# PSUM bank placement and hand-off signalling for the output-projection and gate transposes in a fused adaLN attention + MoE block

A Trainium2 kernel in raw Bass, reviewed for correctness before it was run.

## The reference

~~~python
import numpy as np
import jax
import jax.numpy as jnp
def _softmax(x, axis=-1):
    return jax.nn.softmax(x, axis=axis)
def _gelu(x):
    return jax.nn.gelu(x, approximate=True)
def _silu(x):
    return jax.nn.silu(x)
def _sigmoid(x):
    return jax.nn.sigmoid(x)
def _layernorm(x, axis=-1, eps=1e-05):
    m = jnp.mean(x, axis=axis, keepdims=True)
    v = jnp.var(x, axis=axis, keepdims=True)
    return (x - m) / jnp.sqrt(v + eps)
def _scatter_add(tgt, idx, src, axis=0):
    return tgt.at[idx].add(src)
def _segment_sum(src, seg, n):
    return jax.ops.segment_sum(src, seg, n)
kernel_name = 'mk_adaln_d1_jaxref_r8_92ca05'
def setup_inputs(seed: int=0):
    np.random.seed(seed)
    _w = jnp.asarray
    def _L0_attn_setup():
        import jax, jax.numpy as jnp
        import numpy as np
        D_MODEL = 128
        NUM_HEADS = 16
        HEAD_DIM = D_MODEL // NUM_HEADS
        key = jax.random.key(seed)
        ks = jax.random.split(key, 5)
        B, S = (1, 512)
        scale = 0.02
        return {'x': jax.random.normal(ks[0], (B, S, D_MODEL), dtype=jnp.float32), 'w_q': jax.random.normal(ks[1], (D_MODEL, D_MODEL), dtype=jnp.float32) * scale, 'w_k': jax.random.normal(ks[2], (D_MODEL, D_MODEL), dtype=jnp.float32) * scale, 'w_v': jax.random.normal(ks[3], (D_MODEL, D_MODEL), dtype=jnp.float32) * scale, 'w_o': jax.random.normal(ks[4], (D_MODEL, D_MODEL), dtype=jnp.float32) * scale}
    _L0_attn_in = _L0_attn_setup()
    def _L0_ffn_setup():
        import jax, jax.numpy as jnp
        import numpy as np
        SL, BS, HS, FF, E, TOPK = (256, 2, 128, 512, 8, 2)
        key = jax.random.key(seed)
        ks = jax.random.split(key, 6)
        T = SL * BS
        x = jax.random.normal(ks[0], (SL, BS, HS), jnp.float32)
        scores = jax.random.uniform(ks[1], (T, E), jnp.float32)
        expert_weights = jax.random.uniform(ks[2], (T, TOPK), jnp.float32)
        expert_indices = jax.random.randint(ks[3], (T, TOPK), 0, E, jnp.int32)
        w1 = jax.random.normal(ks[4], (E, HS, FF), jnp.float32) * (1.0 / np.sqrt(HS))
        w2 = jax.random.normal(ks[5], (E, FF, HS), jnp.float32) * (1.0 / np.sqrt(FF))
        bias = jnp.zeros((HS,), jnp.float32)
        return dict(x=x, scores=scores, expert_weights=expert_weights, expert_indices=expert_indices, w1=w1, w2=w2, bias=bias)
    _L0_ffn_in = _L0_ffn_setup()
    _L0_c = _w((lambda *s: np.random.randn(*s).astype(np.float32) * 0.05)(2, 128))
    _L0_wmod = _w((lambda *s: np.random.randn(*s).astype(np.float32) * 0.05)(128, 6 * 128) * 128 ** (-0.5))
    _d = {'L0_attn_x': _L0_attn_in['x'], 'L0_attn_w_q': _L0_attn_in['w_q'], 'L0_attn_w_k': _L0_attn_in['w_k'], 'L0_attn_w_v': _L0_attn_in['w_v'], 'L0_attn_w_o': _L0_attn_in['w_o'], 'L0_ffn_scores': _L0_ffn_in['scores'], 'L0_ffn_expert_weights': _L0_ffn_in['expert_weights'], 'L0_ffn_expert_indices': _L0_ffn_in['expert_indices'], 'L0_ffn_w1': _L0_ffn_in['w1'], 'L0_ffn_w2': _L0_ffn_in['w2'], 'L0_ffn_bias': _L0_ffn_in['bias'], 'L0_c': _L0_c, 'L0_wmod': _L0_wmod}
    _x0 = _d['L0_attn_x']
    _d['L0_attn_x'] = jax.random.normal(jax.random.fold_in(jax.random.key(seed), 1), (2, 1024, 128), dtype=_x0.dtype)
    del _x0
    return _d
def reference(L0_attn_x, L0_attn_w_q, L0_attn_w_k, L0_attn_w_v, L0_attn_w_o, L0_ffn_scores, L0_ffn_expert_weights, L0_ffn_expert_indices, L0_ffn_w1, L0_ffn_w2, L0_ffn_bias, L0_c, L0_wmod):
    def _L0_attn_ref(x, w_q, w_k, w_v, w_o):
        import jax, jax.numpy as jnp
        import numpy as np
        D_MODEL = 128
        NUM_HEADS = 16
        HEAD_DIM = D_MODEL // NUM_HEADS
        B, S, _ = x.shape
        q = x @ w_q.T
        k = x @ w_k.T
        v = x @ w_v.T
        q = q.reshape(B, S, NUM_HEADS, HEAD_DIM)
        k = k.reshape(B, S, NUM_HEADS, HEAD_DIM)
        v = v.reshape(B, S, NUM_HEADS, HEAD_DIM)
        scale = HEAD_DIM ** (-0.5)
        scores = jnp.einsum('bqhd,bkhd->bhqk', q, k) * scale
        weights = jax.nn.softmax(scores, axis=-1)
        out = jnp.einsum('bhqk,bkhd->bqhd', weights, v)
        concat = out.reshape(B, S, D_MODEL)
        return concat @ w_o.T
    def _L0_ffn_ref(x, scores, expert_weights, expert_indices, w1, w2, bias):
        import jax, jax.numpy as jnp
        import numpy as np
        SL, BS, HS, FF, E, TOPK = (256, 2, 128, 512, 8, 2)
        sl, bs, hs = x.shape
        n_exp = w1.shape[0]
        top_k = expert_indices.shape[-1]
        xf = x.reshape(-1, hs)
        flat_idx = expert_indices.reshape(-1)
        flat_w = expert_weights.reshape(-1)
        order = jnp.argsort(flat_idx)
        tok = order // top_k
        tokens_per_expert = jnp.bincount(flat_idx, length=n_exp).astype(jnp.int32)
        xs = xf[tok]
        h = jax.nn.gelu(jax.lax.ragged_dot(xs, w1, tokens_per_expert), approximate=False)
        ys = jax.lax.ragged_dot(h, w2, tokens_per_expert)
        ys = ys * flat_w[order][:, None]
        out = jnp.zeros_like(xf).at[tok].add(ys)
        return out.reshape(sl, bs, hs) + bias
    x = L0_attn_x
    mod = (_silu(L0_c) @ L0_wmod).reshape(L0_c.shape[0], 6, 1, -1)
    sa, ca, ga, sb, cb, gb = (mod[:, 0], mod[:, 1], mod[:, 2], mod[:, 3], mod[:, 4], mod[:, 5])
    ga = (2 * (ga >= 0) - 1) * jnp.maximum(jnp.abs(ga), 0.25)
    gb = (2 * (gb >= 0) - 1) * jnp.maximum(jnp.abs(gb), 0.25)
    h = _layernorm(x, axis=-1) * (1 + ca) + sa
    x = x + ga * _L0_attn_ref(h, L0_attn_w_q, L0_attn_w_k, L0_attn_w_v, L0_attn_w_o)
    h = _layernorm(x, axis=-1) * (1 + cb) + sb
    x = x + gb * _L0_ffn_ref(h, L0_ffn_scores, L0_ffn_expert_weights, L0_ffn_expert_indices, L0_ffn_w1, L0_ffn_w2, L0_ffn_bias)
    return x
_drawn_inputs = setup_inputs
def setup_inputs(seed=0):
    import zlib
    import numpy as np
    out = dict(_drawn_inputs(seed))
    spreads = {'L0_ffn_bias': (0.0, 0.317)}
    factors = {'L0_attn_w_q': 8.0, 'L0_attn_w_k': 8.0, 'L0_attn_w_v': 8.0, 'L0_attn_w_o': 8.0}
    for name, (base, spread) in spreads.items():
        noise = np.random.default_rng([zlib.crc32(name.encode()), seed]).standard_normal(out[name].shape)
        drawn = base * np.exp(spread * noise) if base else spread * noise
        out[name] = jnp.asarray(drawn.astype(out[name].dtype))
    for name, factor in factors.items():
        out[name] = (out[name] * factor).astype(out[name].dtype)
    return out
~~~

## The kernel before

This version failed with a data race:

~~~text
PsumBankConflict: PSUM bank conflict (core 0): Activation READ(ps) and the earlier PE WRITE(ps) both use PSUM bank 1, partitions 0-31, and nothing orders them: the earlier instruction is PE instruction #54 and engine Activation is only synchronized with PE instructions through #52. Two engines may not access one 2048-byte PSUM bank within the same 32-partition quadrant at the same time, reads included and whether or not their bytes overlap (here partitions 0-127 on PE and 0-127 on Activation): the bank is one single-ported RAM per partition and the hardware does not arbitrate. On trn2 the NEFF runs to completion and NRT reports TRAINIUM_NC_ERROR_TYPE_PSUM_COLLISION (NRT_EXEC_COMPLETED_WITH_ERR, code 1004), a colliding read can return corrupted data and a colliding Activation or DVE write is mostly dropped; measured for every pairing of a PE write, an Activation read or write and a DVE read or write in one block, clean across quadrants and across banks. Order the two with a semaphore wait, or put them on different banks. (neuron-cc's scheduler fences such pairs, in a pass concourse does not run; Tile serializes the accesses to each PSUM bank.)
Prior Instruction I-2534 :  PE Matmult out=[dt.float32@ps_set+896:[[4096, 128], [1, 128]]] in=[dt.float32@ident_set:[[128, 128], [1, 128]], dt.float32@wo_g_set+128:[[256, 128], [1, 128]]] start_tensor_calc=True stop_tensor_calc=True is_transpose=True tile_size=(128, 128) tile_position=(0, 0)  update:S[wo_turned]++1
[cut]
~~~

~~~python
from contextlib import ExitStack
import concourse.bass as bass
from concourse import mybir
F32 = mybir.dt.float32
BF16 = mybir.dt.bfloat16
I32 = mybir.dt.int32
ALU = mybir.AluOpType
ACT = mybir.ActivationFunctionType
AX = mybir.AxisListType
P = 128
EPS = 1e-5
def adaln_block(nc, x, w_q, w_k, w_v, w_o, expert_weights, expert_indices, w1, w2, bias, c, wmod, out):
    B, S, D = x.shape
    H, HD = 16, 8
    assert D == P and H * HD == D
    T = B * S
    NT = T // P
    TB = S // P
    CH = 512
    NCH = T // CH
    CT = CH // P
    E, _, FF = w1.shape
    FT, TOPK = expert_indices.shape
    assert FT == CH
    FB = FF // P
    PARTS = 3
    TERMS = 6
    ROWS = TERMS * HD
    MROWS = 2
    HG = 64
    QH = 4
    G = B * H // QH
    HALVES = S // CH
    U = G * HALVES
    SLOTS = 4
    KT = S // P
    VC = HD + 1
    SCALE = float(HD) ** -0.5
    XB = KT * QH
    MT = QH * CT
    PRING = 4
    ctx = ExitStack()
    with ctx:
        def sb(name, shape, dt=F32):
            return ctx.enter_context(nc.sbuf_tensor(name, shape, dt))
        def sem(name):
            return ctx.enter_context(nc.semaphore(name))
        q_rows = nc.dram_tensor("q_rows", [B * H, ROWS, S], BF16).ap()
        k_rows = nc.dram_tensor("k_rows", [B * H, ROWS, S], BF16).ap()
        gate_rows = nc.dram_tensor("gate_rows", [E, FT], F32).ap()
        x_sb = sb("x_sb", [P, NT, D])
        xn = sb("xn", [P, NT, D])
        h_t = sb("h_t", [P, T])
        w_nat = sb("w_nat", [P, 4, D])
        w_t = sb("w_t", [P, 3, D])
        wo_g = sb("wo_g", [P, B, D])
        wo_t = sb("wo_t", [P, B, D])
        wmod_sb = sb("wmod_sb", [P, 6 * D])
        c_sb = sb("c_sb", [B, D])
        c_t = sb("c_t", [P, 5, B])
        mod = sb("mod", [P, 6, B])
        sgn = sb("sgn", [P, 2, B])
        mag = sb("mag", [P, 2, B])
        bias_sb = sb("bias_sb", [P, 1])
        gbb = sb("gbb", [P, B])
        gbb_w = sb("gbb_w", [P, B, P])
        gbb_tok = sb("gbb_tok", [P, B, D])
        ident = sb("ident", [P, P])
        ident_b = sb("ident_b", [P, P], BF16)
        ones = sb("ones", [P, P])
        bn = sb("bn", [P, NT, 6])
        mv = sb("mv", [P, NT, 2])
        ve = sb("ve", [P, NT])
        sd = sb("sd", [P, NT])
        rs = sb("rs", [P, 4, NT])
        split = sb("split", [P, NCH, 2, PARTS, CH], BF16)
        resid = sb("resid", [P, 2, CH])
        v_all = sb("v_all", [P, G, KT, QH, VC])
        v_st = sb("v_st", [P, 2, KT, QH, VC])
        q_buf = [sb(f"q_buf{n}", [P, 2, CH], BF16) for n in range(SLOTS)]
        k_buf = [sb(f"k_buf{n}", [P, 2, S], BF16) for n in range(2)]
        negmax = sb("negmax", [P, 2, CT, 2])
        zeros = sb("zeros", [P, CT, 2])
        mparts = sb("mparts", [P, 2, CT, 2, MROWS], BF16)
        mrow_sb = [sb(f"mrow_sb{n}", [2 * MROWS, CH], BF16) for n in range(2)]
        probs = sb("probs", [P, PRING, QH, CH])
        o_sb = sb("o_sb", [P, CH])
        o_rec = sb("o_rec", [P, CT, QH])
        heads = sb("heads", [P, B, HALVES, CT, D])
        heads_t = sb("heads_t", [P, NCH, CH])
        idx_i = sb("idx_i", [P, CT, TOPK], I32)
        idx_f = sb("idx_f", [P, CT, TOPK])
        ew = sb("ew", [P, CT, TOPK])
        hit = sb("hit", [P, E, CT, TOPK])
        gate = sb("gate", [P, CT, E])
        gate_t = sb("gate_t", [E, FT])
        gate_b = sb("gate_b", [P, E, FT])
        h2_t = sb("h2_t", [P, FT])
        w1_sb = [sb(f"w1_sb{n}", [P, FF]) for n in range(2)]
        w2_sb = [sb(f"w2_sb{n}", [P, FB, D]) for n in range(2)]
        act = sb("act", [P, 2, FT])
        acg = sb("acg", [P, 2, FT])
        y_t = sb("y_t", [P, FT])
        res = sb("res", [P, NT, D])
        ps = ctx.enter_context(nc.psum_tensor("ps", [P, 8, 512], F32))
        row_scores = [ps[:, 0:2, :], ps[:, 2:4, :]]
        col_scores = [ps[:, 4, :], ps[:, 5, :]]
        acc = ps[:, 6, :]
        misc = ps[:, 7, :]
        names = ["c_in", "wts_in", "wmod_in", "small_in", "ident_made", "fills_made",
                 "w_turned", "w_turned_sb", "silu", "mod_mm", "mod_made", "gates_made", "wo_made", "wo_turned",
                 "wo_turned_sb", "stats", "var_ready", "sd_ready", "rstd", "xn_made", "xn_turned", "h_made",
                 "qk_mm", "v_mm", "part_high", "resid_made", "part_mid", "part_low", "v_made", "q_spilled",
                 "k_spilled", "v_staged", "gate_made", "gate_turned", "gate_t_sb", "gate_spilled", "gate_b_in",
                 "gbb_made", "gbb_mm", "gbb_tok_made", "x_biased",
                 "row_mm", "max_done", "max_split", "m_turned", "m_copied", "m_rows_a", "m_rows_b",
                 "col_mm", "exp_done", "value_mm", "acc_copied", "o_turned", "o_rec_made", "o_made",
                 "hd_turned", "hd_sb", "proj_mm", "x1_made", "st2", "var2", "sd2", "rstd2", "xn2", "xn2_turned", "h2_made",
                 "w1_in0", "w1_in1", "w2_in0", "w2_in1", "ff1_mm", "gelu_done", "gated", "ff2_mm", "y_sb", "y_turned",
                 "y_added", "stored"]
        s = {n: sem(n) for n in names}
        x_in = [sem(f"x_in{n}") for n in range(NCH)]
        q_in = [sem(f"q_in{n}") for n in range(SLOTS)]
        k_in = [sem(f"k_in{n}") for n in range(2)]
        block = ctx.enter_context(nc.Block())
        x_rows = x.rearrange("b (t p) d -> p (b t) d", p=P)
        out_rows = out.rearrange("b (t p) d -> p (b t) d", p=P)
        q_write = q_rows.rearrange("(b h) (d t) n -> b (h d) t n", b=B, t=TERMS)
        k_write = k_rows.rearrange("(b h) (d t) n -> b (h d) t n", b=B, t=TERMS)
        def load_q(eng, buf, g, half):
            for par in range(2):
                src = q_rows.rearrange("(g r two) w n -> g two w r n", r=2, two=2)[g, par][:, :, half * CH:(half + 1) * CH]
                eng.dma_start(q_buf[buf][HG * par:HG * par + ROWS, :, :], src).then_inc(q_in[buf], 16)
        def load_k(eng, buf, g):
            for par in range(2):
                src = k_rows.rearrange("(g r two) w n -> g two w r n", r=2, two=2)[g, par]
                eng.dma_start(k_buf[buf][HG * par:HG * par + ROWS, :, :], src).then_inc(k_in[buf], 16)
        def stage_values(eng, buf, g):
            eng.dma_start(v_st[:, buf, :, :, :], v_all[:, g, :, :, :]).then_inc(s["v_staged"], 16)
        def send_max_rows(eng, v_next, buf, pair):
            eng.wait_ge(s["m_copied"], 2 * v_next - 1 + pair)
            for par in range(2):
                eng.dma_start(q_buf[buf][HG * par + ROWS:HG * par + ROWS + MROWS, pair, :],
                              mrow_sb[pair][MROWS * par:MROWS * par + MROWS, :]).then_inc(
                                  s["m_rows_b" if pair else "m_rows_a"], 16)
        @block.sync
        def _(sp):
            for n in range(NCH):
                sp.dma_start(x_sb[:, n * CT:(n + 1) * CT, :], x_rows[:, n * CT:(n + 1) * CT, :]).then_inc(x_in[n], 16)
                if n == 0:
                    sp.dma_start(wmod_sb[:, :], wmod).then_inc(s["wmod_in"], 16)
            ew_v = expert_weights.rearrange("(t p) k -> p t k", p=P)
            ei_v = expert_indices.rearrange("(t p) k -> p t k", p=P)
            sp.dma_start(ew[:, :, :], ew_v).then_inc(s["small_in"], 16)
            sp.dma_start(idx_i[:, :, :], ei_v).then_inc(s["small_in"], 16)
            for n in range(NCH):
                b, at = n // HALVES, (n % HALVES) * CH
                sp.wait_ge(s["part_high"], 2 * n + 2)
                sp.wait_ge(s["part_mid"], 2 * n + 2)
                sp.wait_ge(s["part_low"], 2 * n + 2)
                t = 0
                for k in (3, 2, 1):
                    sp.dma_start(q_write[b][:, t:t + k, at:at + CH], split[:, n, 0, 0:k, :]).then_inc(s["q_spilled"], 16)
                    t += k
                t = 0
                for part, k in enumerate((3, 2, 1)):
                    sp.dma_start(k_write[b][:, t:t + k, at:at + CH],
                                 split[:, n, 1, part:part + 1, :].to_broadcast([P, k, CH])).then_inc(s["k_spilled"], 16)
                    t += k
            sp.wait_ge(s["q_spilled"], 48 * NCH)
            sp.wait_ge(s["k_spilled"], 48 * NCH)
            sp.wait_ge(s["fills_made"], 6)
            load_k(sp, 0, 0)
            load_q(sp, 0, 0, 0)
            load_q(sp, 1, 0, 1)
            load_k(sp, 1, 1)
            load_q(sp, 2, 1, 0)
            load_q(sp, 3, 1, 1)
            sp.wait_ge(s["v_made"], NT)
            stage_values(sp, 0, 0)
            stage_values(sp, 1, 1)
            sp.wait_ge(s["gate_t_sb"], CT)
            sp.dma_start(gate_rows[:, :], gate_t[:, :]).then_inc(s["gate_spilled"], 16)
            sp.wait_ge(s["gate_spilled"], 16)
            sp.dma_start(gate_b[:, :, :], gate_rows.rearrange("(o e) t -> o e t", o=1).to_broadcast([P, E, FT])).then_inc(s["gate_b_in"], 16)
            send_max_rows(sp, 1, 0, 0)
            send_max_rows(sp, 1, 0, 1)
            def slots(i, last):
                for t in range(SLOTS):
                    u = i * SLOTS + t
                    if not (last and t == SLOTS - 1):
                        send_max_rows(sp, u + 2, (t + 1) % SLOTS, 0)
                        send_max_rows(sp, u + 2, (t + 1) % SLOTS, 1)
                    if not last:
                        sp.wait_ge(s["col_mm"], (u + 1) * XB)
                        load_q(sp, t, i * 2 + t // 2 + 2, t % 2)
                        if t % 2 == 1:
                            load_k(sp, t // 2, i * 2 + t // 2 + 2)
                            sp.wait_ge(s["value_mm"], PRING + KT * (u + 1))
                            stage_values(sp, t // 2, i * 2 + t // 2 + 2)
            with sp.Fori(0, U // SLOTS - 1) as i:
                slots(i, False)
            slots(U // SLOTS - 1, True)
            w1_v = w1.rearrange("e k f -> k e f")
            w2_v = w2.rearrange("e (b p) d -> p e b d", p=P)
            for n in range(2):
                sp.dma_start(w1_sb[n][:, :], w1_v[:, n, :]).then_inc(s[f"w1_in{n}"], 16)
                sp.dma_start(w2_sb[n][:, :, :], w2_v[:, n, :, :]).then_inc(s[f"w2_in{n}"], 16)
            for n in range(1, NCH):
                sp.wait_ge(s["x1_made"], (n + 1) * CT)
                sp.dma_start(out_rows[:, n * CT:(n + 1) * CT, :], res[:, n * CT:(n + 1) * CT, :]).then_inc(s["stored"], 16)
            with sp.Fori(0, E // 2 - 1) as i:
                for n in range(2):
                    sp.wait_ge(s["ff1_mm"], (i * 2 + n + 1) * FB)
                    sp.dma_start(w1_sb[n][:, :], w1_v[:, i * 2 + n + 2, :]).then_inc(s[f"w1_in{n}"], 16)
                    sp.wait_ge(s["ff2_mm"], (i * 2 + n + 1) * FB)
                    sp.dma_start(w2_sb[n][:, :, :], w2_v[:, i * 2 + n + 2, :, :]).then_inc(s[f"w2_in{n}"], 16)
            sp.wait_ge(s["y_added"], CT)
            sp.dma_start(out_rows[:, 0:CT, :], res[:, 0:CT, :]).then_inc(s["stored"], 16)
            sp.wait_ge(s["stored"], 16 * NCH)
        @block.gpsimd
        def _(pool):
            pool.memset(ident[:, :], 0.0).then_inc(s["fills_made"], 1)
            pool.wait_ge(s["fills_made"], 1)
            pool.affine_select(out=ident[:, :], in_=ident[:, :], compare_op=ALU.not_equal, fill=1.0, base=0,
                               pattern=[[-1, P]], channel_multiplier=1).then_inc(s["ident_made"], 1)
            pool.wait_ge(s["ident_made"], 1)
            pool.tensor_copy(ident_b[:, :], ident[:, :]).then_inc(s["ident_made"], 1)
            pool.memset(ones[:, :], 1.0).then_inc(s["fills_made"], 1)
            pool.memset(v_all[:, :, :, :, :], 1.0).then_inc(s["fills_made"], 1)
            pool.memset(k_buf[0][:, :, :], 1.0).then_inc(s["fills_made"], 1)
            pool.memset(k_buf[1][:, :, :], 1.0).then_inc(s["fills_made"], 1)
            pool.memset(zeros[:, :, :], 0.0).then_inc(s["fills_made"], 1)
            for n in range(2 * NCH):
                pool.wait_ge(s["part_mid"], n + 1)
                pool.tensor_tensor(split[:, n // 2, n % 2, 2, :], resid[:, n % 2, :], split[:, n // 2, n % 2, 1, :],
                                   ALU.subtract).then_inc(s["part_low"], 1)
            pool.wait_ge(s["gbb_tok_made"], 1)
            pool.wait_ge(s["xn_made"], NT)
            for n in range(CT, NT):
                pool.tensor_tensor(x_sb[:, n, :], x_sb[:, n, :], gbb_tok[:, n // TB, :], ALU.add).then_inc(s["x_biased"], 1)
            def split_max(v_next):
                for pair in range(2):
                    pool.wait_ge(s["max_done"], 2 + MT * (v_next - 1) + (pair + 1) * MT // 2)
                    pool.tensor_tensor(mparts[:, pair, :, :, 0], negmax[:, pair, :, :], zeros[:, :, :],
                                       ALU.add).then_inc(s["max_split"], 1)
                    pool.wait_ge(s["max_split"], 4 * v_next - 3 + 2 * pair)
                    pool.tensor_tensor(mparts[:, pair, :, :, 1], negmax[:, pair, :, :], mparts[:, pair, :, :, 0],
                                       ALU.subtract).then_inc(s["max_split"], 1)
            pool.wait_ge(s["fills_made"], 6)
            split_max(1)
            def slots(i, last):
                for t in range(SLOTS):
                    u = i * SLOTS + t
                    if not (last and t == SLOTS - 1):
                        split_max(u + 2)
            with pool.Fori(0, U // SLOTS - 1) as i:
                slots(i, False)
            slots(U // SLOTS - 1, True)
        @block.scalar
        def _(ac):
            ac.dma_start(c_sb[:, :], c).then_inc(s["c_in"], 16)
            for n, w in enumerate((w_q, w_k, w_v, w_o)):
                ac.dma_start(w_nat[:, n, :], w).then_inc(s["wts_in"], 16)
            ac.dma_start(bias_sb[:, :], bias.rearrange("(p o) -> p o", o=1)).then_inc(s["small_in"], 16)
            ac.wait_ge(s["w_turned"], 1)
            ac.activation(c_t[:, 0, :], ps[:, 0, 384:384 + B], ACT.Exp, scale=-1.0).then_inc(s["silu"], 1)
            ac.activation(w_t[:, :, :], ps[:, 0, 0:384].rearrange("p (n d) -> p n d", n=3), ACT.Copy).then_inc(s["w_turned_sb"], 1)
            for b in range(B):
                ac.wait_ge(s["var_ready"], b + 1)
                ac.activation(sd[:, b * TB:(b + 1) * TB], ve[:, b * TB:(b + 1) * TB], ACT.Sqrt).then_inc(s["sd_ready"], 1)
            ac.wait_ge(s["mod_made"], 2)
            for n in range(NCH):
                b = n // HALVES
                ac.wait_ge(s["xn_turned"], n + 1)
                ac.activation(h_t[:, n * CH:(n + 1) * CH], ps[:, 2 + n % 2, :], ACT.Identity,
                              bias=mod[:, 0, b:b + 1], scale=mod[:, 1, b:b + 1]).then_inc(s["h_made"], 1)
                for w in range(2):
                    ac.wait_ge(s["qk_mm"], 2 * n + w + 1)
                    ac.activation(split[:, n, w, 0, :], ps[:, 4 + w, :], ACT.Copy).then_inc(s["part_high"], 1)
                ac.wait_ge(s["fills_made"], 3)
                ac.wait_ge(s["v_mm"], n + 1)
                for t in range(CT):
                    tile = n * CT + t
                    ac.activation(v_all[:, (tile // TB) * (G // B):(tile // TB + 1) * (G // B), tile % TB, :, 0:HD],
                                  ps[:, 6, t * P:(t + 1) * P].rearrange("p (q j d) -> p q j d", q=G // B, j=QH),
                                  ACT.Copy).then_inc(s["v_made"], 1)
                for w in range(2):
                    ac.wait_ge(s["resid_made"], 2 * n + w + 1)
                    ac.activation(split[:, n, w, 1, :], resid[:, w, :], ACT.Copy).then_inc(s["part_mid"], 1)
            ac.wait_ge(s["gbb_made"], B + 1)
            ac.wait_ge(s["gbb_mm"], B)
            ac.activation(gbb_tok[:, :, :], ps[:, 1, 0:B * D].rearrange("p (b d) -> p b d", b=B), ACT.Copy).then_inc(s["gbb_tok_made"], 1)
            ac.wait_ge(s["wo_turned"], 1)
            ac.activation(wo_t[:, :, :], ps[:, 1, 256:256 + B * D].rearrange("p (b d) -> p b d", b=B), ACT.Copy).then_inc(s["exp_done"], 2)
            def copy_max(pair, v_next):
                ac.wait_ge(s["m_turned"], 2 * v_next - 1 + pair)
                ac.activation(mrow_sb[pair][:, :], misc_b[0:2 * MROWS, :], ACT.Copy).then_inc(s["m_copied"], 1)
            def copy_acc(u_next):
                ac.wait_ge(s["value_mm"], PRING + KT * u_next)
                ac.activation(o_sb[:, :], acc, ACT.Copy).then_inc(s["acc_copied"], 1)
            misc_b = misc.bitcast(BF16)[:, 0:CH]
            copy_max(0, 1)
            copy_max(1, 1)
            def slots(i, last):
                for t in range(SLOTS):
                    u = i * SLOTS + t
                    for n in range(XB):
                        kt, j = n // QH, n % QH
                        if j == 0:
                            ac.wait_ge(s["value_mm"], KT * u + kt + 1)
                        ac.wait_ge(s["col_mm"], XB * u + n + 1)
                        ac.activation(probs[:, kt % PRING, j, :], col_scores[n % 2], ACT.Exp,
                                      scale=SCALE).then_inc(s["exp_done"], 1)
                        if n == ACC_AFTER and t > 0:
                            copy_acc(u)
                        if not (last and t == SLOTS - 1):
                            if n == MA_AFTER + 1:
                                copy_max(0, u + 2)
                            if n == MB_AFTER + 1:
                                copy_max(1, u + 2)
                copy_acc((i + 1) * SLOTS)
            with ac.Fori(0, U // SLOTS - 1) as i:
                slots(i, False)
            slots(U // SLOTS - 1, True)
            for n in range(NCH):
                ac.wait_ge(s["hd_turned"], n + 1)
                ac.activation(heads_t[:, n, :], ps[:, 4 + n % 2, :], ACT.Copy).then_inc(s["hd_sb"], 1)
            ac.wait_ge(s["var2"], 1)
            ac.activation(sd[:, 0:CT], ve[:, 0:CT], ACT.Sqrt).then_inc(s["sd2"], 1)
            ac.wait_ge(s["xn2_turned"], 1)
            ac.activation(h2_t[:, :], ps[:, 6, :], ACT.Identity, bias=mod[:, 3, 0:1], scale=mod[:, 4, 0:1]).then_inc(s["h2_made"], 1)
            def gelus(i):
                for n in range(2 * FB):
                    g = i * 2 * FB + n
                    ac.wait_ge(s["ff1_mm"], g + 1)
                    ac.wait_ge(s["gated"], g + 1)
                    ac.activation(act[:, n % 2, :], ps[:, n % 2, :], ACT.Gelu).then_inc(s["gelu_done"], 1)
            with ac.Fori(0, E // 2) as i:
                gelus(i)
            ac.wait_ge(s["ff2_mm"], E * FB)
            ac.activation(y_t[:, :], ps[:, 2, :], ACT.Identity, bias=gbb[:, 0:1], scale=mod[:, 5, 0:1]).then_inc(s["y_sb"], 1)
        @block.vector
        def _(ve_):
            v = ve_
            def rstd_chain(a, b, ready_sem, ready, count, chain_sem):
                v.wait_ge(ready_sem, ready)
                v.reciprocal(rs[:, 0, a:b], sd[:, a:b]).then_inc(chain_sem, 1)
                v.wait_ge(chain_sem, count + 1)
                v.tensor_tensor(rs[:, 1, a:b], rs[:, 0, a:b], rs[:, 0, a:b], ALU.mult).then_inc(chain_sem, 1)
                v.wait_ge(chain_sem, count + 2)
                v.tensor_tensor(rs[:, 2, a:b], rs[:, 1, a:b], ve[:, a:b], ALU.mult).then_inc(chain_sem, 1)
                v.wait_ge(chain_sem, count + 3)
                v.tensor_scalar(rs[:, 1, a:b], rs[:, 2, a:b], -0.5, 1.5, ALU.mult, ALU.add).then_inc(chain_sem, 1)
                v.wait_ge(chain_sem, count + 4)
                v.tensor_tensor(rs[:, 3, a:b], rs[:, 0, a:b], rs[:, 1, a:b], ALU.mult).then_inc(chain_sem, 1)
                v.wait_ge(chain_sem, count + 5)
            v.wait_ge(s["silu"], 1)
            v.tensor_scalar(c_t[:, 1, :], c_t[:, 0, :], 1.0, None, ALU.add).then_inc(s["silu"], 1)
            v.wait_ge(s["silu"], 2)
            v.reciprocal(c_t[:, 2, :], c_t[:, 1, :]).then_inc(s["silu"], 1)
            v.wait_ge(s["silu"], 3)
            v.wait_ge(s["w_turned_sb"], 1)
            v.tensor_tensor(c_t[:, 3, :], ps[:, 0, 384:384 + B], c_t[:, 2, :], ALU.mult).then_inc(s["silu"], 1)
            v.wait_ge(s["mod_mm"], 1)
            v.tensor_copy(mod[:, :, :], ps[:, 1, 0:6 * B].rearrange("p (n b) -> p n b", n=6)).then_inc(s["mod_made"], 1)
            v.wait_ge(s["mod_made"], 1)
            v.tensor_scalar(mod[:, 1:5:3, :], mod[:, 1:5:3, :], 1.0, None, ALU.add).then_inc(s["mod_made"], 1)
            done = 0
            for b in range(B):
                for t in range(TB):
                    n = b * TB + t
                    if t % CT == 0:
                        v.wait_ge(x_in[n // CT], 16)
                    v.bn_stats(bn[:, n, :], x_sb[:, n, :]).then_inc(s["stats"], 1)
                    done += 1
                for t in range(TB):
                    n = b * TB + t
                    v.wait_ge(s["stats"], done - TB + t + 1)
                    v.bn_aggr(mv[:, n, :], bn[:, n, :]).then_inc(s["stats"], 1)
                done += TB
                v.wait_ge(s["stats"], done)
                v.tensor_scalar(ve[:, b * TB:(b + 1) * TB], mv[:, b * TB:(b + 1) * TB, 1], EPS, None, ALU.add).then_inc(s["var_ready"], 1)
                rstd_chain(b * TB, (b + 1) * TB, s["sd_ready"], b + 1, 5 * b, s["rstd"])
                for t in range(TB):
                    n = b * TB + t
                    v.tensor_scalar(xn[:, n, :], x_sb[:, n, :], mv[:, n, 0:1], rs[:, 3, n:n + 1],
                                    ALU.subtract, ALU.mult).then_inc(s["xn_made"], 1)
            v.tensor_scalar(sgn[:, :, :], mod[:, 2:6:3, :], 0.0, 2.0, ALU.is_ge, ALU.mult).then_inc(s["gates_made"], 1)
            v.scalar_tensor_tensor(out=mag[:, :, :], in0=mod[:, 2:6:3, :], scalar=-1.0, in1=mod[:, 2:6:3, :],
                                   op0=ALU.mult, op1=ALU.max).then_inc(s["gates_made"], 1)
            v.wait_ge(s["gates_made"], 2)
            v.tensor_scalar(mag[:, :, :], mag[:, :, :], 0.25, None, ALU.max).then_inc(s["gates_made"], 1)
            v.wait_ge(s["gates_made"], 3)
            v.scalar_tensor_tensor(out=mod[:, 2:6:3, :], in0=sgn[:, :, :], scalar=-1.0, in1=mag[:, :, :],
                                   op0=ALU.add, op1=ALU.mult).then_inc(s["gates_made"], 1)
            v.wait_ge(s["gates_made"], 4)
            v.wait_ge(s["wts_in"], 64)
            for b in range(B):
                v.tensor_scalar(wo_g[:, b, :], w_nat[:, 3, :], mod[:, 2, b:b + 1], None, ALU.mult).then_inc(s["wo_made"], 1)
            v.wait_ge(s["small_in"], 48)
            v.tensor_scalar(gbb[:, :], mod[:, 5, :], bias_sb[:, 0:1], None, ALU.mult).then_inc(s["gbb_made"], 1)
            v.wait_ge(s["gbb_made"], 1)
            v.wait_ge(s["fills_made"], 2)
            for b in range(B):
                v.tensor_scalar(gbb_w[:, b, :], ones[:, :], gbb[:, b:b + 1], None, ALU.mult).then_inc(s["gbb_made"], 1)
            for n in range(2 * NCH):
                v.wait_ge(s["part_high"], n + 1)
                if n >= 2:
                    v.wait_ge(s["part_low"], n - 1)
                v.tensor_tensor(resid[:, n % 2, :], ps[:, 4 + n % 2, :], split[:, n // 2, n % 2, 0, :],
                                ALU.subtract).then_inc(s["resid_made"], 1)
            v.tensor_copy(idx_f[:, :, :], idx_i[:, :, :]).then_inc(s["gate_made"], 1)
            v.wait_ge(s["gate_made"], 1)
            for e in range(E):
                v.scalar_tensor_tensor(out=hit[:, e, :, :], in0=idx_f[:, :, :], scalar=float(e), in1=ew[:, :, :],
                                       op0=ALU.is_equal, op1=ALU.mult).then_inc(s["gate_made"], 1)
            v.wait_ge(s["gate_made"], 1 + E)
            v.tensor_reduce(gate[:, :, :].rearrange("p t e -> p e t"), hit[:, :, :, :], AX.X, ALU.add).then_inc(s["gate_made"], 1)
            for t in range(CT):
                v.wait_ge(s["gate_turned"], t + 1)
                v.tensor_copy(gate_t[:, t * P:(t + 1) * P], ps[0:E, 0, t * P:(t + 1) * P]).then_inc(s["gate_t_sb"], 1)
            v.wait_ge(s["v_made"], NT)
            v.memset(acc, 0.0).then_inc(s["value_mm"], PRING)
            v.wait_ge(s["gate_t_sb"], CT)
            v.tensor_copy(o_rec[:, 0, 0:1], ones[:, 0:1]).then_inc(s["max_done"], 2)
            def row_max(v_next, m):
                v.wait_ge(s["row_mm"], MT * (v_next - 1) + m + 1)
                j, t = m // CT, m % CT
                v.tensor_reduce(negmax[:, j // 2, t, j % 2:j % 2 + 1], row_scores[m % 2].rearrange("p a k -> p (a k)"),
                                AX.X, ALU.max, negate=True).then_inc(s["max_done"], 1)
            def normalise(u_next, b, quad, half):
                o = misc.rearrange("p (t j w) -> p t j w", t=CT, j=QH)
                v.wait_ge(s["o_turned"], u_next)
                v.reciprocal(o_rec[:, :, :], o[:, :, :, HD]).then_inc(s["o_rec_made"], 1)
                v.wait_ge(s["o_rec_made"], u_next)
                v.tensor_tensor(heads[:, b, half, :, bass.ds(quad * QH * HD, QH * HD)].rearrange("p t (j d) -> p t j d", j=QH), o[:, :, :, 0:HD],
                                o_rec[:, :, :].rearrange("p t (j o) -> p t j o", o=1).to_broadcast([P, CT, QH, HD]),
                                ALU.mult).then_inc(s["o_made"], 1)
            for m in range(MT):
                row_max(1, m)
            def slots(i, last):
                for t in range(SLOTS):
                    u = i * SLOTS + t
                    for m in range(MT):
                        if not (last and t == SLOTS - 1):
                            row_max(u + 2, m)
                        if m == NORM_AFTER and t > 0:
                            normalise(u, i // 2, i % 2 * 2 + (t - 1) // 2, (t - 1) % 2)
                normalise((i + 1) * SLOTS, i // 2, i % 2 * 2 + 1, 1)
            with v.Fori(0, U // SLOTS - 1) as i:
                slots(i, False)
            slots(U // SLOTS - 1, True)
            for n in range(NCH):
                v.wait_ge(s["proj_mm"], n + 1)
                if n == 1:
                    v.wait_ge(s["x_biased"], NT - CT)
                for t in range(CT):
                    v.tensor_tensor(res[:, n * CT + t, :], ps[:, n % 2, t * P:(t + 1) * P], x_sb[:, n * CT + t, :],
                                    ALU.add).then_inc(s["x1_made"], 1)
                if n == 0:
                    for t in range(CT):
                        v.wait_ge(s["x1_made"], t + 1)
                        v.bn_stats(bn[:, t, :], res[:, t, :]).then_inc(s["st2"], 1)
                    for t in range(CT):
                        v.wait_ge(s["st2"], t + 1)
                        v.bn_aggr(mv[:, t, :], bn[:, t, :]).then_inc(s["st2"], 1)
                    v.wait_ge(s["st2"], 2 * CT)
                    v.tensor_scalar(ve[:, 0:CT], mv[:, 0:CT, 1], EPS, None, ALU.add).then_inc(s["var2"], 1)
                    rstd_chain(0, CT, s["sd2"], 1, 0, s["rstd2"])
                    for t in range(CT):
                        v.tensor_scalar(xn[:, t, :], res[:, t, :], mv[:, t, 0:1], rs[:, 3, t:t + 1],
                                        ALU.subtract, ALU.mult).then_inc(s["xn2"], 1)
            v.wait_ge(s["gate_b_in"], 16)
            v.tensor_copy(o_rec[:, 0, 0:1], ones[:, 0:1]).then_inc(s["gated"], 2)
            def gates(i):
                for n in range(2 * FB):
                    g = i * 2 * FB + n
                    v.wait_ge(s["gelu_done"], g + 1)
                    v.tensor_tensor(acg[:, n % 2, :], act[:, n % 2, :], gate_b[:, i * 2 + n // FB, :], ALU.mult).then_inc(s["gated"], 1)
            with v.Fori(0, E // 2) as i:
                gates(i)
            for t in range(CT):
                v.wait_ge(s["y_turned"], t + 1)
                v.tensor_tensor(res[:, t, :], ps[:, 3, t * P:(t + 1) * P], res[:, t, :], ALU.add).then_inc(s["y_added"], 1)
        @block.tensor
        def _(pe):
            pe.wait_ge(s["ident_made"], 2)
            pe.wait_ge(s["wts_in"], 64)
            pe.wait_ge(s["c_in"], 16)
            for n in range(3):
                pe.transpose(ps[:, 0, n * P:(n + 1) * P], w_nat[:, n, :], ident[:, :])
            pe.transpose(ps[:, 0, 384:384 + B], c_sb[:, :], ident[0:B, 0:B]).then_inc(s["w_turned"], 1)
            pe.wait_ge(s["silu"], 4)
            pe.wait_ge(s["wmod_in"], 16)
            for n in range(6):
                mm = pe.matmul(ps[:, 1, n * B:(n + 1) * B], wmod_sb[:, n * D:(n + 1) * D], c_t[:, 3, :], start=True, stop=True)
            mm.then_inc(s["mod_mm"], 1)
            pe.wait_ge(s["w_turned_sb"], 1)
            def turn_xn(n):
                for t in range(CT):
                    pe.wait_ge(s["xn_made"], n * CT + t + 1)
                    mm = pe.transpose(ps[:, 2 + n % 2, t * P:(t + 1) * P], xn[:, n * CT + t, :], ident[:, :])
                mm.then_inc(s["xn_turned"], 1)
            turn_xn(0)
            for n in range(NCH):
                if n + 1 < NCH:
                    if n >= 1:
                        pe.wait_ge(s["h_made"], n)
                    turn_xn(n + 1)
                pe.wait_ge(s["h_made"], n + 1)
                for w in range(2):
                    if n >= 1:
                        pe.wait_ge(s["resid_made"], 2 * n - 1 + w)
                    pe.matmul(ps[:, 4 + w, :], w_t[:, w, :], h_t[:, n * CH:(n + 1) * CH], start=True, stop=True).then_inc(s["qk_mm"], 1)
                if n >= 1:
                    pe.wait_ge(s["v_made"], n * CT)
                for t in range(CT):
                    mm = pe.matmul(ps[:, 6, t * P:(t + 1) * P], h_t[:, (n * CT + t) * P:(n * CT + t + 1) * P], w_t[:, 2, :],
                                   start=True, stop=True)
                mm.then_inc(s["v_mm"], 1)
            pe.wait_ge(s["gbb_made"], 1 + B)
            for b in range(B):
                pe.matmul(ps[:, 1, b * D:(b + 1) * D], gbb_w[:, b, :], ident[:, :], start=True, stop=True).then_inc(s["gbb_mm"], 1)
            pe.wait_ge(s["wo_made"], B)
            for b in range(B):
                mm = pe.transpose(ps[:, 1, 256 + b * D:256 + (b + 1) * D], wo_g[:, b, :], ident[:, :])
            mm.then_inc(s["wo_turned"], 1)
            pe.wait_ge(s["gate_made"], 2 + E)
            for t in range(CT):
                pe.transpose(ps[0:E, 0, t * P:(t + 1) * P], gate[:, t, :], ident[:, :]).then_inc(s["gate_turned"], 1)
            pe.wait_ge(s["exp_done"], 2)
            pe.wait_ge(s["h_made"], NCH)
            pe.wait_ge(s["value_mm"], PRING)
            misc_b = misc.bitcast(BF16)[:, 0:CH]
            def row_tile(v_next, buf, kbuf, m, first):
                j, t = m // CT, m % CT
                r = HG * (j % 2)
                if m == 0:
                    pe.wait_ge(*q_ready(v_next, buf))
                    if first is not None:
                        pe.wait_ge(k_in[kbuf], first)
                pe.wait_ge(s["max_done"], MT * (v_next - 1) + m + 1)
                for a in range(S // 512):
                    mm = pe.matmul(row_scores[m % 2][:, a, :], q_buf[buf][r:r + ROWS, j // 2, t * P:(t + 1) * P],
                                   k_buf[kbuf][r:r + ROWS, j // 2, a * 512:(a + 1) * 512], start=True, stop=True)
                mm.then_inc(s["row_mm"], 1)
            def turn_max(v_next, pair):
                pe.wait_ge(s["max_split"], 4 * v_next - 2 + 2 * pair)
                for t in range(CT):
                    mm = pe.transpose(misc_b[0:2 * MROWS, t * P:(t + 1) * P],
                                      mparts[:, pair, t, :, :].rearrange("p j w -> p (j w)"), ident_b[:, :])
                mm.then_inc(s["m_turned"], 1)
            def turn_out(u_next):
                pe.wait_ge(s["acc_copied"], u_next)
                for t in range(CT):
                    mm = pe.transpose(misc[:, t * P:(t + 1) * P], o_sb[:, t * P:(t + 1) * P], ident[:, :])
                mm.then_inc(s["o_turned"], 1)
            def q_ready(v_next, buf):
                return q_in[buf], q_count[0]
            q_count = [32]
            k_first = 32
            for m in range(MT):
                row_tile(1, 0, 0, m, k_first if m == 0 else None)
            turn_max(1, 0)
            pe.wait_ge(s["m_copied"], 1)
            turn_max(1, 1)
            def slots(i, last):
                for t in range(SLOTS):
                    u = i * SLOTS + t
                    more = not (last and t == SLOTS - 1)
                    nb = (t + 1) % SLOTS
                    q_count[0] = 32 * (i + 1) if t < SLOTS - 1 else 32 * (i + 2)
                    new_k = None
                    if nb % 2 == 0:
                        new_k = 32 * (i + 1) if t < SLOTS - 1 else 32 * (i + 2)
                    m = 0
                    for n in range(XB):
                        kt, j = n // QH, n % QH
                        r = HG * (j % 2)
                        if n == 0:
                            pe.wait_ge(s["m_rows_a"], 32 * (u + 1))
                        if n == 2:
                            pe.wait_ge(s["m_rows_b"], 32 * (u + 1))
                        pe.wait_ge(s["exp_done"], XB * u + n + 1)
                        pe.matmul(col_scores[n % 2], k_buf[t // 2][r:r + ROWS + MROWS, j // 2, kt * P:(kt + 1) * P],
                                  q_buf[t][r:r + ROWS + MROWS, j // 2, :], start=True, stop=True).then_inc(s["col_mm"], 1)
                        while more and m < MT and m * ROW_PACE <= n * 10:
                            row_tile(u + 2, nb, nb // 2, m, new_k)
                            m += 1
                        if n % QH == 1 and kt >= 1:
                            value_tile_at(u, t, i, kt - 1)
                        if n == TURN_OUT_AFTER and t > 0:
                            pe.wait_ge(s["m_copied"], 2 * (u + 1))
                            turn_out(u)
                        if more and n == MA_AFTER:
                            if t > 0:
                                pe.wait_ge(s["o_made"], u)
                            turn_max(u + 2, 0)
                        if more and n == MB_AFTER:
                            pe.wait_ge(s["m_copied"], 2 * (u + 1) + 1)
                            turn_max(u + 2, 1)
                    value_tile_at(u, t, i, KT - 1)
                    if t == SLOTS - 1:
                        if more:
                            pe.wait_ge(s["m_copied"], 2 * (u + 2))
                        turn_out(u + 1)
                        pe.wait_ge(s["o_made"], u + 1)
            def value_tile_at(u, t, i, kt):
                pe.wait_ge(s["exp_done"], 2 + XB * u + QH * (kt + 1))
                if kt == 0:
                    if t % 2 == 0:
                        pe.wait_ge(s["v_staged"], 16 * (i * 2 + t // 2 + 1))
                    if t > 0:
                        pe.wait_ge(s["acc_copied"], u)
                for j in range(QH):
                    mm = pe.matmul(acc[32 * j:32 * j + VC, :], v_st[:, t // 2, kt, j, :], probs[:, kt % PRING, j, :],
                                   start=(kt == 0), stop=(kt == KT - 1))
                mm.then_inc(s["value_mm"], 1)
            with pe.Fori(0, U // SLOTS - 1) as i:
                slots(i, False)
            slots(U // SLOTS - 1, True)
            def turn_heads(n):
                b, half = n // HALVES, n % HALVES
                if n >= 2:
                    pe.wait_ge(s["hd_sb"], n - 1)
                for t in range(CT):
                    mm = pe.transpose(ps[:, 4 + n % 2, t * P:(t + 1) * P], heads[:, b, half, t, :],
                                      ident[:, :])
                mm.then_inc(s["hd_turned"], 1)
            turn_heads(0)
            for n in range(NCH):
                if n + 1 < NCH:
                    turn_heads(n + 1)
                pe.wait_ge(s["hd_sb"], n + 1)
                if n >= 2:
                    pe.wait_ge(s["x1_made"], (n - 1) * CT)
                for t in range(CT):
                    mm = pe.matmul(ps[:, n % 2, t * P:(t + 1) * P], heads_t[:, n, t * P:(t + 1) * P], wo_t[:, n // HALVES, :],
                                   start=True, stop=True)
                mm.then_inc(s["proj_mm"], 1)
            for t in range(CT):
                pe.wait_ge(s["xn2"], t + 1)
                mm = pe.transpose(ps[:, 6, t * P:(t + 1) * P], xn[:, t, :], ident[:, :])
            mm.then_inc(s["xn2_turned"], 1)
            pe.wait_ge(s["h2_made"], 1)
            pe.wait_ge(s["x1_made"], NT)
            def ff1(i, n, count):
                if n % FB == 0:
                    pe.wait_ge(s[f"w1_in{n // FB}"], 16 * (i + 1))
                pe.matmul(ps[:, n % 2, :], w1_sb[n // FB][:, (n % FB) * P:(n % FB + 1) * P], h2_t[:, :],
                          start=True, stop=True).then_inc(s["ff1_mm"], 1)
            def ff2(i, n, start, stop):
                if n % FB == 0:
                    pe.wait_ge(s[f"w2_in{n // FB}"], 16 * (i + 1))
                pe.wait_ge(s["gated"], i * 2 * FB + n + 3)
                pe.matmul(ps[:, 2, :], w2_sb[n // FB][:, n % FB, :], acg[:, n % 2, :], start=start, stop=stop,
                          skip_group_check=True).then_inc(s["ff2_mm"], 1)
            def experts(i, first, last):
                for n in range(2 * FB):
                    if not (last and n == 2 * FB - 1):
                        if n + 1 < 2 * FB:
                            ff1(i, n + 1, None)
                        else:
                            ff1(i + 1, 0, None)
                    ff2(i, n, first and n == 0, last and n == 2 * FB - 1)
            ff1(0, 0, None)
            experts(0, True, False)
            with pe.Fori(1, E // 2 - 1) as i:
                experts(i, False, False)
            experts(E // 2 - 1, False, True)
            pe.wait_ge(s["y_sb"], 1)
            for t in range(CT):
                pe.transpose(ps[:, 3, t * P:(t + 1) * P], y_t[:, t * P:(t + 1) * P], ident[:, :]).then_inc(s["y_turned"], 1)
ACC_AFTER = 3
TURN_OUT_AFTER = 8
NORM_AFTER = 6
MA_AFTER = 18
MB_AFTER = 29
ROW_PACE = 16
_INS = ["L0_attn_x", "L0_attn_w_q", "L0_attn_w_k", "L0_attn_w_v", "L0_attn_w_o", "L0_ffn_expert_weights",
        "L0_ffn_expert_indices", "L0_ffn_w1", "L0_ffn_w2", "L0_ffn_bias", "L0_c", "L0_wmod"]
def kernel(**inputs):
    import numpy as _np
    import concourse.bacc as _bacc
    from concourse import mybir as _mybir
    from concourse.bass_utils import run_bass_kernel_spmd as _run
    nc = _bacc.Bacc("TRN2", target_bir_lowering=False, num_devices=1)
    arrays, args = {}, []
    for name in _INS:
        a = _np.ascontiguousarray(inputs[name])
        arrays[f"in_{name}_dram"] = a
        args.append(nc.dram_tensor(f"in_{name}_dram", a.shape, _mybir.dt.from_np(a.dtype), kind="ExternalInput").ap())
    out = nc.dram_tensor("out_dram", inputs["L0_attn_x"].shape, _mybir.dt.float32, kind="ExternalOutput").ap()
    adaln_block(nc, *args, out)
    r = _run(nc, [arrays], core_ids=[0])
    return r.results[0]["out_dram"]
~~~

## The change

The kernel computes one adaLN block (modulation, layernorm, 16-head attention, gated residual, then the expert FFN on the first 512 tokens), with hand-written semaphores across five engines. This revision keeps PE writes and evacuating reads off the same PSUM bank. The gated output-projection transposes move to bank 7, away from the gate-bias broadcast in bank 1. The four gate transposes signal once, after the last one, and Vector evacuates them in a single copy.

~~~diff
--- before.py
+++ after.py
@@ -178,9 +178,9 @@
             load_q(sp, 3, 1, 1)
             sp.wait_ge(s["v_made"], NT)
             stage_values(sp, 0, 0)
             stage_values(sp, 1, 1)
-            sp.wait_ge(s["gate_t_sb"], CT)
+            sp.wait_ge(s["gate_t_sb"], 1)
             sp.dma_start(gate_rows[:, :], gate_t[:, :]).then_inc(s["gate_spilled"], 16)
             sp.wait_ge(s["gate_spilled"], 16)
             sp.dma_start(gate_b[:, :, :], gate_rows.rearrange("(o e) t -> o e t", o=1).to_broadcast([P, E, FT])).then_inc(s["gate_b_in"], 16)
             send_max_rows(sp, 1, 0, 0)
@@ -291,9 +291,9 @@
             ac.wait_ge(s["gbb_made"], B + 1)
             ac.wait_ge(s["gbb_mm"], B)
             ac.activation(gbb_tok[:, :, :], ps[:, 1, 0:B * D].rearrange("p (b d) -> p b d", b=B), ACT.Copy).then_inc(s["gbb_tok_made"], 1)
             ac.wait_ge(s["wo_turned"], 1)
-            ac.activation(wo_t[:, :, :], ps[:, 1, 256:256 + B * D].rearrange("p (b d) -> p b d", b=B), ACT.Copy).then_inc(s["exp_done"], 2)
+            ac.activation(wo_t[:, :, :], ps[:, 7, 0:B * D].rearrange("p (b d) -> p b d", b=B), ACT.Copy).then_inc(s["exp_done"], 2)
             def copy_max(pair, v_next):
                 ac.wait_ge(s["m_turned"], 2 * v_next - 1 + pair)
                 ac.activation(mrow_sb[pair][:, :], misc_b[0:2 * MROWS, :], ACT.Copy).then_inc(s["m_copied"], 1)
             def copy_acc(u_next):
@@ -416,14 +416,13 @@
                 v.scalar_tensor_tensor(out=hit[:, e, :, :], in0=idx_f[:, :, :], scalar=float(e), in1=ew[:, :, :],
                                        op0=ALU.is_equal, op1=ALU.mult).then_inc(s["gate_made"], 1)
             v.wait_ge(s["gate_made"], 1 + E)
             v.tensor_reduce(gate[:, :, :].rearrange("p t e -> p e t"), hit[:, :, :, :], AX.X, ALU.add).then_inc(s["gate_made"], 1)
-            for t in range(CT):
-                v.wait_ge(s["gate_turned"], t + 1)
-                v.tensor_copy(gate_t[:, t * P:(t + 1) * P], ps[0:E, 0, t * P:(t + 1) * P]).then_inc(s["gate_t_sb"], 1)
+            v.wait_ge(s["gate_turned"], 1)
+            v.tensor_copy(gate_t[:, :], ps[0:E, 0, :]).then_inc(s["gate_t_sb"], 1)
             v.wait_ge(s["v_made"], NT)
             v.memset(acc, 0.0).then_inc(s["value_mm"], PRING)
-            v.wait_ge(s["gate_t_sb"], CT)
+            v.wait_ge(s["gate_t_sb"], 1)
             v.tensor_copy(o_rec[:, 0, 0:1], ones[:, 0:1]).then_inc(s["max_done"], 2)
             def row_max(v_next, m):
                 v.wait_ge(s["row_mm"], MT * (v_next - 1) + m + 1)
                 j, t = m // CT, m % CT
@@ -523,13 +522,14 @@
             for b in range(B):
                 pe.matmul(ps[:, 1, b * D:(b + 1) * D], gbb_w[:, b, :], ident[:, :], start=True, stop=True).then_inc(s["gbb_mm"], 1)
             pe.wait_ge(s["wo_made"], B)
             for b in range(B):
-                mm = pe.transpose(ps[:, 1, 256 + b * D:256 + (b + 1) * D], wo_g[:, b, :], ident[:, :])
+                mm = pe.transpose(ps[:, 7, b * D:(b + 1) * D], wo_g[:, b, :], ident[:, :])
             mm.then_inc(s["wo_turned"], 1)
             pe.wait_ge(s["gate_made"], 2 + E)
             for t in range(CT):
-                pe.transpose(ps[0:E, 0, t * P:(t + 1) * P], gate[:, t, :], ident[:, :]).then_inc(s["gate_turned"], 1)
+                mm = pe.transpose(ps[0:E, 0, t * P:(t + 1) * P], gate[:, t, :], ident[:, :])
+            mm.then_inc(s["gate_turned"], 1)
             pe.wait_ge(s["exp_done"], 2)
             pe.wait_ge(s["h_made"], NCH)
             pe.wait_ge(s["value_mm"], PRING)
             misc_b = misc.bitcast(BF16)[:, 0:CH]
~~~

## The check

The check is the build for the chip, then a run in the instruction-level simulator with its race detector on. The run must end, and the outputs must be finite and agree with the reference within bounds. The ways it can end:

A. it passes
B. a data race: two accesses to the same memory (SBUF, PSUM or DRAM) that nothing orders, a PSUM bank conflict among them
C. a semaphore race: a wait that different increments can meet, or an increment or clear that is not ordered with a wait and can change what the wait sees
D. deadlock or hang: instructions wait on each other for ever, whether the build finds the cycle, the simulator stops, or the run times out
E. NaN or inf turns up in an output or on the way
F. wrong values: finite, but they differ from the reference by more than the check allows
G. a read of memory that was never written or still holds another tile's data, or an access out of bounds
H. the build refuses the kernel: no space, an operand or instruction that the hardware rules do not allow, or a check of the builder such as low-precision accumulation
I. the chip stops the program with an error

## The review, before the run

**Edited area**

- Bank 1: ACT reads `gbb_tok` after `gbb_mm >= B`. PE's next write there is `row_tile(1, 0, 0, 0, ...)`, behind `pe.wait_ge(s["exp_done"], 2)`. That increment comes from the later ACT copy of `wo_t`. Safe.
- Bank 7: nothing uses it earlier. The `wo_t` read follows `wo_turned`, and `turn_max(1, 0)` comes after the same `exp_done` wait. Safe.
- Bank 0: one `gate_turned` increment follows four transposes. Vector copies all of `ps[0:E, 0, :]`, and SP and Vector both wait `gate_t_sb >= 1`. The first row tile needs `max_done >= 1`, which is raised after that copy. No stale `CT` count remains.

**Setup**

- Banks 2/3 (`h_made`), 4/5 (`part_high`, then `resid_made`) and 6 (`v_made`) alternate correctly.
- `resid` reuse waits for `part_low`.
- `gate_made` reaches 1 + 8 + 1 = 10 = 2 + E.
- `fills_made` reaches 6.

**Attention loop** (U = 16, XB = 32, MT = 16)

- Score banks: the two-credit start of `max_done` and `exp_done` gives a correct two-deep ring.
- `probs`: the four credits from the `value_mm` memset match PRING.
- Accumulator bank 6: `acc_copied` guards kt = 0, or is waited at the end of the trip.
- `q_buf`, `k_buf`, `mrow_sb`, `mparts` and `negmax` reuse is ordered through `col_mm`, `m_rows_*`, `max_split`, `row_mm` and `max_done`.
- No wait cycle found.

**Suspicion 1: `v_staged`**

Two `stage_values` DMAs are in flight on one semaphore while PE waits for 16. The Trainium skill's DMA page says DMAs in flight should not share a semaphore, because completions are not FIFO. The `q_buf` and `k_buf` buffers and the chunks of `x_sb` have their own (`q_in`, `k_in`, `x_in`). If the checker treats same-queue completions as unordered, this is a semaphore race, and it comes earliest in time.

**Suspicion 2: bank 7 in the last slot (u = 15)**

- PE issues `turn_out(15)` at n = 8, and Vector reads the bank in `normalise(15)`.
- The wait `pe.wait_ge(s["o_made"], u)` sits under `if more and n == MA_AFTER`, and `more` is False here.
- At the end of the slot PE issues `turn_out(16)`, whose only new wait is `acc_copied >= 16`. ACT raises that after depending only on PE (`col_mm`, `value_mm`).
- No row maxima run in this slot, so no path leads from Vector's read to PE's overwrite. The wait for `o_made` of `u + 1` comes after the write.
- This is an unordered write after read on the same bytes and bank.

**Suspicion 3: the tail, bank 3 (least trusted)**

- PE runs `pe.transpose(ps[:, 3, t * P:(t + 1) * P], ...).then_inc(s["y_turned"], 1)` four times with no wait between them.
- Vector does `v.wait_ge(s["y_turned"], t + 1)` and reads tile t from bank 3.
- At t = 0 Vector is ordered after the first transpose only. Transposes 1 to 3 write the same bank and quadrants with nothing ordering them against that read.
- Disjoint columns do not help. The skill's PSUM page makes the hazard per bank and 32-partition quadrant.
- This is the per-tile pattern that the edit removed for `gate_turned`, and it remains here.

**Rest of the tail**

- Projection banks 0/1 use one `proj_mm` per chunk and wait on `x1_made`. Safe.
- The head transposes wait on `hd_sb`. Safe.
- FFN banks 0/1 and `acg` are ordered through `gated`. Bank 2 accumulates all 32 matmuls before ACT reads it. Safe.

**Values**

- The three-part bf16 split of q and k, with six products, keeps the scores near fp32.
- The max rows carry two bf16 parts, and the same row scales the denominator, so its rounding cancels.
- Unused accumulator partitions are zeroed by the memset.
- Shapes and allocations differ little from a version that already built and ran.

Suspicions 2 and 3 are not closed by any line of code. Only an earlier stop at `v_staged` would give the first failure a different label.

A 3%, B 66%, C 24%, D 2%, E 1%, F 2%, G 1%, H 1%, I 0%

Forecast: B

## The result

The version failed with a semaphore race.

~~~text
SemaphoreRace: PE (I-2672) waits for semaphore $131 v_staged >= 16, which can be met by SP (I-111) (incremented it to 16) and also by SP (I-112) (incremented it to 32): on hardware the wait may pass after either.
~~~

## The repair

A later version passed the same check. Against the failing version:

~~~diff
--- before.py
+++ after.py
@@ -121,6 +121,7 @@
         s = {n: sem(n) for n in names}
         x_in = [sem(f"x_in{n}") for n in range(NCH)]
         q_in = [sem(f"q_in{n}") for n in range(SLOTS)]
+        v_in = [sem(f"v_in{n}") for n in range(2)]
         k_in = [sem(f"k_in{n}") for n in range(2)]
         block = ctx.enter_context(nc.Block())
         x_rows = x.rearrange("b (t p) d -> p (b t) d", p=P)
@@ -136,7 +137,7 @@
                 src = k_rows.rearrange("(g r two) w n -> g two w r n", r=2, two=2)[g, par]
                 eng.dma_start(k_buf[buf][HG * par:HG * par + ROWS, :, :], src).then_inc(k_in[buf], 16)
         def stage_values(eng, buf, g):
-            eng.dma_start(v_st[:, buf, :, :, :], v_all[:, g, :, :, :]).then_inc(s["v_staged"], 16)
+            eng.dma_start(v_st[:, buf, :, :, :], v_all[:, g, :, :, :]).then_inc(v_in[buf], 16)
         def send_max_rows(eng, v_next, buf, pair):
             eng.wait_ge(s["m_copied"], 2 * v_next - 1 + pair)
             for par in range(2):
@@ -479,8 +480,8 @@
                     v.tensor_tensor(acg[:, n % 2, :], act[:, n % 2, :], gate_b[:, i * 2 + n // FB, :], ALU.mult).then_inc(s["gated"], 1)
             with v.Fori(0, E // 2) as i:
                 gates(i)
+            v.wait_ge(s["y_turned"], 1)
             for t in range(CT):
-                v.wait_ge(s["y_turned"], t + 1)
                 v.tensor_tensor(res[:, t, :], ps[:, 3, t * P:(t + 1) * P], res[:, t, :], ALU.add).then_inc(s["y_added"], 1)
         @block.tensor
         def _(pe):
@@ -604,13 +605,15 @@
                     if t == SLOTS - 1:
                         if more:
                             pe.wait_ge(s["m_copied"], 2 * (u + 2))
+                        else:
+                            pe.wait_ge(s["o_made"], u)
                         turn_out(u + 1)
                         pe.wait_ge(s["o_made"], u + 1)
             def value_tile_at(u, t, i, kt):
                 pe.wait_ge(s["exp_done"], 2 + XB * u + QH * (kt + 1))
                 if kt == 0:
                     if t % 2 == 0:
-                        pe.wait_ge(s["v_staged"], 16 * (i * 2 + t // 2 + 1))
+                        pe.wait_ge(v_in[t // 2], 16 * (i + 1))
                     if t > 0:
                         pe.wait_ge(s["acc_copied"], u)
                 for j in range(QH):
@@ -671,7 +674,8 @@
             experts(E // 2 - 1, False, True)
             pe.wait_ge(s["y_sb"], 1)
             for t in range(CT):
-                pe.transpose(ps[:, 3, t * P:(t + 1) * P], y_t[:, t * P:(t + 1) * P], ident[:, :]).then_inc(s["y_turned"], 1)
+                mm = pe.transpose(ps[:, 3, t * P:(t + 1) * P], y_t[:, t * P:(t + 1) * P], ident[:, :])
+            mm.then_inc(s["y_turned"], 1)
 ACC_AFTER = 3
 TURN_OUT_AFTER = 8
 NORM_AFTER = 6
~~~

## Which parts matter

Each of these was run through the same check:

- the repair without its part at lines 139 to 139 (from `eng.dma_start(v_st[:, buf, :, :, :], v_all[:, g, :, :, :]).then_inc(s[`) of the failing version: deadlocked ("DeadlockException: Deadlock detected! / simulate(): machine quiescent with 24 timeline(s) still parked — deadlock: /   core 0 I-137: parked on SemWait { wait: SyncWait { sync_type: semaphore, id: 145, ant_name: Some("m_copied"), wait_mode: sem_ge_reg, wait_value: None, wait_reg: Some("SP_tmp_134") }, receive_overhead_ns: 0 }")
- the repair without its part at lines 482 to 483 (from `for t in range(CT):`) of the failing version: deadlocked ("DeadlockException: Deadlock detected! / simulate(): machine quiescent with 8 timeline(s) still parked — deadlock: /   core 0 I-2429: parked on SemWait { wait: SyncWait { sync_type: semaphore, id: 175, ant_name: Some("y_turned"), wait_mode: sem_ge_imm, wait_value: Some(2), wait_reg: None }, receive_overhead_ns: 7 }")
- the repair without its part at lines 607 to 607 (from `turn_out(u + 1)`) of the failing version: failed with a data race ("PsumBankConflict: PSUM bank conflict (core 0): PE WRITE(ps) and the earlier DVE READ(ps) both use PSUM bank 7, partitions 0-31, and nothing orders them: the earlier instruction is DVE instruction #381 and engine PE is only synchronized with DVE instructions through #379. Two engines may not access one 2048-byte PSUM bank within the same 32-partition quadrant at the same time, reads included and whether or not their bytes overlap (here partitions 0-127 on DVE and 0-127 on PE): the bank is one single-ported RAM per partition and the hardware does not arbit")
- the repair without its part at lines 613 to 613 (from `pe.wait_ge(s["v_staged"], 16 * (i * 2 + t // 2 + 1))`) of the failing version: deadlocked ("DeadlockException: Deadlock detected! / simulate(): machine quiescent with 24 timeline(s) still parked — deadlock: /   core 0 I-137: parked on SemWait { wait: SyncWait { sync_type: semaphore, id: 145, ant_name: Some("m_copied"), wait_mode: sem_ge_reg, wait_value: None, wait_reg: Some("SP_tmp_134") }, receive_overhead_ns: 0 }")
- the repair without its part at lines 674 to 674 (from `pe.transpose(ps[:, 3, t * P:(t + 1) * P], y_t[:, t * P:(t + 1) * P], i`) of the failing version: failed with a data race ("PsumBankConflict: PSUM bank conflict (core 0): DVE READ(ps) and the earlier PE WRITE(ps) both use PSUM bank 3, partitions 0-31, and nothing orders them: the earlier instruction is PE instruction #1890 and engine DVE is only synchronized with PE instructions through #1887. Two engines may not access one 2048-byte PSUM bank within the same 32-partition quadrant at the same time, reads included and whether or not their bytes overlap (here partitions 0-127 on PE and 0-127 on DVE): the bank is one single-ported RAM per partition and the hardware does not arbi")
- only the part of the repair at lines 124 to 124 (from `k_in = [sem(f"k_in{n}") for n in range(2)]`) of the failing version: failed with a semaphore race, as before

## Why

The fault is one semaphore counting two DMAs that are in flight together. `stage_values` raises `s["v_staged"]` by 16 whichever half of `v_st` it fills. SP issues `stage_values(sp, 0, 0)` and `stage_values(sp, 1, 1)` back to back with no wait between them.

PE's first use is in `value_tile_at`: `pe.wait_ge(s["v_staged"], 16 * (i * 2 + t // 2 + 1))`. At i = 0, t = 0 this asks for 16. The author's count takes 16 to mean that buffer 0 has landed, but nothing makes the first DMA finish first. The message says exactly this: the wait can be met by I-111 (to 16) and also by I-112 (to 32). By code order those two instructions are the two initial stagings.

The diff did not create this. Its lines cured the bank 1 conflict at which the earlier version stopped, and the run now reaches the staging wait.

**What removes it.** Three parts of the repair belong together:
- the declaration of `v_in`, one semaphore per buffer;
- the increment `v_in[buf]`;
- the wait `pe.wait_ge(v_in[t // 2], 16 * (i + 1))`.

The next DMA on the same semaphore is issued only after `sp.wait_ge(s["value_mm"], PRING + KT * (u + 1))`. By then PE has already passed the wait for the previous staging of that buffer. So one increment alone can meet each wait, and this is a cure rather than a silencing.

The declaration alone still gave the semaphore race. With the increment or the wait left out, the run deadlocked:
- PE reaches `value_tile_at(0, 0, i, 0)` at n = 5 of the first unit, and there it waits on a semaphore that nothing raises.
- `turn_max(u + 2, 0)` comes later in PE's code, at n = 18.
- Without it ACT makes no third `m_copied` increment.
- SP's `send_max_rows` for that unit waits for 3, which fits the printed SP waiter. PE's own waiter is not among the printed text.

**Two further faults.** Parts of the repair that have nothing to do with `v_staged` remove two PSUM conflicts waiting behind it.

- **Bank 7.** Without the `else` branch at line 607, PE's write races a Vector read. Counting Vector's instructions, without waits, up to the last `row_max` gives 379. The two reads of `normalise(15)` are then #380 and #381. The message has PE synchronised through #379 and the read at #381. So `turn_out(16)` overwrites bank 7 with nothing ordering it after `normalise(15)`.
- **Bank 3.** PE's instructions add up to 1890, and the last four are the `y_t` transposes. With the old per-tile increment, Vector passes after #1887 while #1888 to #1890 still write the bank. The message names #1887 and #1890. The single `y_turned` increment and the single wait at lines 482 to 483 must go together. With the loop wait kept, Vector parks at `y_turned` >= 2 while PE's only increment makes it 1.

Both of these runs contained the three `v_in` parts and got past the staging wait. The `v_in` parts alone, without the PSUM parts, were not run. By the two runs that each left one PSUM part out, they would end in a PSUM conflict.

## On a chip

Yes, it can do harm. The Trainium skill's "DMA: Bandwidth & Descriptors" says that two in-flight DMAs sharing a semaphore can let a wait pass early, since the second's engine completions fill the count, and it reports stale partitions seen on trn2; here PE could multiply by `v_st` values that had not landed. That this kernel does so on a chip was not run.

## The review in hindsight

The review named the cause and chose another letter. Suspicion 1 describes `v_staged` correctly, cites the skill's rule that completions are not FIFO, and notes that "it comes earliest in time".

The step that went wrong is the condition "If the checker treats same-queue completions as unordered". It was left open, although the cited rule answers it for the hardware, and ending C, "a wait that different increments can meet", names the case for the check. The code gave the rest: two `stage_values` calls with no wait between them, against a PE wait for 16 in the first unit. The bank 7 conflict lies in unit 15, and the bank 3 conflict in the tail. Since the question is what fails first, the earliest unclosed suspicion should have carried the forecast. C got 24% and B 66%.

Suspicions 2 and 3 were both right. The runs without lines 607 and 674 stopped at exactly those places, and the reason given for each, the missing `o_made` wait and the per-tile signal, is the one the repair addresses.

## What to carry to other kernels

Where several DMAs add to one semaphore and are in flight at once, a wait for less than their sum does not say which one landed; give each buffer its own semaphore and check that the next DMA on it is issued only after the consumer has passed its wait and finished reading the buffer. When a change cures an early stop, re-examine the untouched code that runs after it, and let the earliest unclosed fault decide the forecast. Per-tile signals into one PSUM bank and branches that drop a wait in the last slot are worth tracing each time: both were real faults here, waiting behind the first.
